# A change to a kernel

A Trainium2 kernel in raw Bass. Each change is traced through the code before it is run; then its result is given, and at the end why.

## The inputs

From the reference program:

~~~python
kernel_name = 'mk_xattn_ffn_d2_seqx_r4_f7cc3b'
~~~

The reference program's inputs, by name, type and shape:

~~~text
x: float32 [4, 512, 256]
ctx_1024: float32 [4, 512, 256]
mask_1x1xSxS_fk0: float32 [1, 1, 512, 512]
mask_Bx1x1xS_ff1: float32 [4, 1, 1, 512]
L0_xattn_wq1: float32 [256, 256]
L0_xattn_bq1: float32 [256]
L0_xattn_wk1: float32 [256, 256]
L0_xattn_bk1: float32 [256]
L0_xattn_wv1: float32 [256, 256]
L0_xattn_bv1: float32 [256]
L0_xattn_wo1: float32 [256, 256]
L0_xattn_bo1: float32 [256]
L0_xattn_wq2: float32 [256, 256]
L0_xattn_bq2: float32 [256]
L0_xattn_wk2: float32 [256, 256]
L0_xattn_bk2: float32 [256]
L0_xattn_wv2: float32 [256, 256]
L0_xattn_bv2: float32 [256]
L0_xattn_wo2: float32 [256, 256]
L0_xattn_bo2: float32 [256]
L0_xattn_w_ff1: float32 [256, 1024]
L0_xattn_b_ff1: float32 [1024]
L0_xattn_w_ff2: float32 [1024, 256]
L0_xattn_b_ff2: float32 [256]
L0_xattn_g1: float32 [256]
L0_xattn_be1: float32 [256]
L0_xattn_g2: float32 [256]
L0_xattn_be2: float32 [256]
L0_xattn_g3: float32 [256]
L0_xattn_be3: float32 [256]
L0_ffn_weight_q: int8 [256, 256]
L0_ffn_weight_scale: float32 [256]
L0_ffn_bias: float32 [256]
L1_xattn_wq_w: float32 [256, 256]
L1_xattn_wq_b: float32 [256]
L1_xattn_wk_w: float32 [256, 256]
L1_xattn_wk_b: float32 [256]
L1_xattn_wv_w: float32 [256, 256]
L1_xattn_wv_b: float32 [256]
L1_xattn_dense_w: float32 [256, 256]
L1_xattn_dense_b: float32 [256]
L1_ffn_router_w: float32 [16, 256]
L1_ffn_gate_up_w: float32 [16, 256, 512]
L1_ffn_down_w: float32 [16, 256, 256]
L1_ffn_shared_gate_w: float32 [512, 256]
L1_ffn_shared_up_w: float32 [512, 256]
L1_ffn_shared_down_w: float32 [256, 512]
~~~

## The kernel

This version passes the check below. Parts that the changes do not touch are left out, as marked.

~~~python
import itertools
from contextlib import ExitStack
import concourse.bass as bass
from concourse import mybir
ALU = mybir.AluOpType
ACT = mybir.ActivationFunctionType
AX = mybir.AxisListType
F32 = mybir.dt.float32
BF16 = mybir.dt.bfloat16
I8 = mybir.dt.int8
I32 = mybir.dt.int32
U32 = mybir.dt.uint32
B, S, D, H = 4, 512, 256, 16
DEPTH = D // H
P = 128
QT = S // P
KD = D // P
DFF = 1024
FT = DFF // P
NE, EH = 16, 256
SH = 512
HG = 4
NG = H // HG
NPAIR = 6
RUNS = ((0, 3, 0), (3, 2, 1), (5, 1, 2))
STACK = DEPTH * NPAIR
ROWS = STACK + 3
ATT = 3
LEAD = 7
AV_AT = 2
UNITS = NG * QT
NS, NT, NM = 2, 2, 3
MAGIC = 1.5 * 2.0 ** 23
CAST = 1.0 / DEPTH ** 0.5
NEG = -1.0e9 / CAST
TT = B * QT
HT = SH // P
TOPK = 2
TILES = 48
SLOTS = B * S
# ... lines 41 to 47 stand in the diff
def group_order():
    streams = [[(n, g) for g in range(NG)] for n in range(NB)]
    masked, cross = streams[2] + streams[3], streams[B] + streams[B + 1]
    mixed = []
    for kind in "MUMUMUMUMMUMUMUU":
        mixed.append((masked if kind == "M" else cross).pop(0))
    return streams[0] + streams[1] + mixed + sum(streams[B + 2:], [])
GROUPS = group_order()
POS = {pair: i for i, pair in enumerate(GROUPS)}
ALL = QT * len(GROUPS)
BEGIN = {pair: FIRST + QT * i for pair, i in POS.items()}
START = tuple(BEGIN[n, 0] for n in range(NB))
SLACK = {0: 0, 2: 0, 3: 0}
TIGHT = {B: 4.25}
LOADED = {(B, 0): 2}
END = tuple(BEGIN[n, NG - 1] + LEAD + QT - 1 for n in range(NB))
VALUES, BEFORE = {}, {}
for _n in sorted(range(NB), key=lambda n: START[n]):
    _until = [max((END[m] for m in VALUES if VALUES[m] == i), default=-1) for i in range(2)]
    VALUES[_n] = _until.index(min(_until))
    BEFORE[_n] = max((m for m in BEFORE if VALUES[m] == VALUES[_n]), key=lambda m: END[m], default=None)
def batch_order():
    early, late, at = {}, {}, {}
    def put(where, step, *ops):
        where.setdefault(step, []).extend(ops)
    def halves(*op):
        return (*op, 0), (*op, 1)
    def quarters(*op):
        return [(*op, t) for t in range(QT)]
    def place(step, *ops, apart=0):
        for i, op in enumerate(ops):
            at.setdefault(round(HG * step) + apart * i, []).append(op)
    def column(step, n, what, m, lag=0.5):
        gap = 2 if n < MIXED else 1
        place(step, *halves("col", n, what, m), apart=gap)
        place(step + gap / HG, ("head", n, what, m))
        place(step + lag + (gap - 1) / HG, ("cut", n, what, m))
    def turned(step, p, i):
        place(step, *halves("turn", p, i), apart=1)
        place(step + 0.25, *halves("hT", p, i), apart=1)
    def attended(e, n, i):
        p = n % B
        place(e - 0.5, *halves("attT", n), apart=1)
        place(e - 0.25, *halves("aT", n), apart=1)
        if n < MIXED:
            for half in range(2):
                place(e + 0.25 + half, *halves("out", n, half), apart=2)
                place(e + 1 + half, ("add", n, half))
            e += 0.5
        else:
            for half in range(2):
                place(e + 0.25 + half / 2, *halves("out", n, half), apart=1)
                place(e + 0.75 + half / 2, ("add", n, half))
        place(e + 1.5, *halves("stats", p, i), apart=1)
        place(e + 2.25, *quarters("apply", p, i), apart=1)
    for n, first in enumerate(START):
# ... lines 104 to 106 left out
        if a == 0:
# ... lines 108 to 123 left out
            else:
                s = first - 15
                place(s - 6, ("in", p))
                place(s, *halves("stats", p, 0), apart=1)
                place(s + 1.25, *quarters("apply", p, 0), apart=1)
                place(s + 2.75, *halves("turn", p, 0), apart=2)
                place(s + 3, *halves("hT", p, 0), apart=2)
                place(s + 3.5, *halves("res", p, 0), apart=2)
# ... lines 132 to 134 left out
                place(s + 1.5, *quarters("fill", p, 0), apart=3)
                place(first - 6, ("mask", p, 1))
                place(first - 3, *quarters("fill", p, 1), apart=3)
                for half in range(2):
                    step = (first - 3.25 if p < 2 else free) + half
                    place(step, *halves("v", n, half), apart=2)
                    place(step + 0.75, ("val", n, half))
        else:
            e = END[n - B] + 4 + SLACK.get(n - B, 3)
            attended(e, n - B, a)
            place(e + 3.75, *halves("affine", p, a), apart=1)
            turned(e + 5.25, p, a)
            place(e + 5.75, *halves("res", p, a), apart=1)
# ... lines 148 to 152 left out
            for half in range(2):
                step = max(free, first - 0.25) + 1.5 * half
                gap = 2 if n < MIXED else 1
                place(step, *halves("v", n, half), apart=gap)
                place(step + (gap + 1) / HG, ("val", n, half))
            if a == 2:
# ... lines 159 to 166 left out
                place(f + 10.5, *halves("stats", p, 3), apart=1)
                place(f + 11.5, *quarters("apply", p, 3), apart=1)
                for t, step in enumerate((12.5, 13, 13.25, 13.5)):
                    place(f + step, ("norm", p, t))
                place(f + 14.25, *halves("stats", p, 4), apart=1)
                place(f + 15.25, *quarters("apply", p, 4), apart=1)
                place(f + 16.5, ("amax", p))
                place(f + 16.5, *halves("res", p, 4), apart=1)
# ... lines 175 to 181 left out
                place(f + 20, *halves("i8add", p), apart=1)
                place(f + 20.5, *halves("stats", p, 5), apart=1)
                place(f + 21.5, *quarters("apply", p, 5), apart=1)
                turned(f + 22.5, p, 5)
                place(f + 23, *halves("res", p, 5), apart=1)
# ... lines 187 to 191 left out
        if a == 2:
# ... lines 193 to 204 left out
            else:
                for m, step in enumerate((1, 2.25, 4.5, 5.5)):
                    place(e + step, ("gate", 0, m), ("up", 0, m))
                for m, step in enumerate((1.5, 3, 5, 6)):
                    place(e + step, ("swish", 0, m))
# ... lines 210 to 245 left out
    if kind in ("turn", "attT", "i8T", "logits", "rank", "gate", "up"):
        return [(kind, *at)]
    if kind in ("col", "v", "out", "ff1"):
        return [(kind, *at[0:-1])] if at[-1] == 0 else []
    if kind in ("ff2", "down"):
        return [(kind, *at[0:2])] if not any(at[2:]) else []
    if kind in ("max", "oT"):
# ... lines 253 to 255 left out
    if kind in ("col", "v", "out", "ff1"):
# ... lines 257 to 262 left out
def jobs_read(kind, *at):
    read_by_act = {"hT": "turn", "aT": "attT", "relu": "ff1", "swish": "gate"}
    if kind in read_by_act:
# ... lines 266 to 271 left out
    if kind in made:
# ... lines 273 to 276 left out
        return "dve", [("down", *at)]
    if kind == "hid":
        return "dve", [("up", *at)]
    if kind == "minus":
        return "act", [("max", *at)]
    if kind == "merge":
        return "dve", [("oT", *at)]
    return "dve", []
ORDER = batch_order()
JOB = {name: j for j, name in enumerate(job for op in ORDER for job in jobs_done(*op))}
READ = {}
for _engine in ("act", "dve"):
    for _op in ORDER:
        if jobs_read(*_op)[0] == _engine:
            for _job in jobs_read(*_op)[1]:
                READ[_job] = (_engine, 1 + sum(e == _engine for e, _ in READ.values()))
BANK, PAST = {}, {}
_free, _last = list(range(NM)), {}
for _op in ORDER:
    for _job in jobs_made(*_op):
        assert _free, _op
        BANK[_job] = _free.pop(0)
        PAST[_job] = _last.get(BANK[_job])
        _last[BANK[_job]] = _job
    for _job in jobs_read(*_op)[1]:
        _free.append(BANK[_job])
PART = {op[1:]: j for j, op in enumerate(op for op in ORDER if op[0] == "cut")}
def build(nc, x, ctxT, am, amT, pmrow, pmcol, wqkv, wo, bqk, brow, bff1, wff1, wff2, wi8,
# ... lines 305 to 311 stand in the diff
        return lasting.enter_context(nc.sbuf_tensor(name, shape, dt))
    cnt = held("cnt", [P, NE], F32)
    identf = held("identf", [P, P], F32)
    acc = held("acc", [P, TT, D], F32)
    tags = held("tags", [P, TT, 2, 2], F32)
    slot = held("slot", [P, TT, 2], U32)
    mask0 = held("mask0", [P, 2 * QT, S], F32)
    hT_last = [held(f"hT{p}", [P, KD, S], F32) for p in range(EARLY_SHARED, B)]
    tagged = lasting.enter_context(nc.semaphore("tagged"))
    s_gu = mask0[:, 0:QT, :].rearrange("p (i k) n -> p i k n", i=2)
    s_dn = mask0[:, QT:QT + 2, :].rearrange("p a (b n) -> p (a b) n", n=D)
    swish = mask0[:, QT + 2:QT + 4, :]
    with ExitStack() as phase:
        def sb(name, shape, dt):
            return phase.enter_context(nc.sbuf_tensor(name, shape, dt))
        def sbs(name, shape, dt, count=B):
            return [sb(f"{name}{p}", shape, dt) for p in range(count)]
        def sem(name):
            return phase.enter_context(nc.semaphore(name))
        def sems(name, count=B):
            return [sem(f"{name}{p}") for p in range(count)]
        identb = sb("identb", [P, P], BF16)
        blank = sb("blank", [P, 2 * KD * DEPTH], F32)
        w_qkv = sb("w_qkv", [P, ATT, 3, KD, D], F32)
        w_o = sb("w_o", [P, ATT, KD, D], F32)
        w_i8 = sb("w_i8", [P, KD * D // 4], I32)
        w_i8b = sb("w_i8b", [P, KD, D], BF16)
# ... lines 339 to 342 left out
        b_row = sb("b_row", [P, NROW, D], F32)
# ... lines 344 to 349 left out
        before = sb("before", [P, P], BF16)
        R = [acc[:, p * QT:(p + 1) * QT, :] for p in range(B)]
        T = sbs("T", [P, QT, D], F32)
        hT = sbs("hT", [P, KD, S], F32, EARLY_SHARED) + hT_last
# ... lines 354 to 361 left out
        hid = [ff_h[:, HT * p:HT * (p + 1), :] for p in range(EARLY_SHARED)]
# ... lines 363 to 392 left out
        bank = [phase.enter_context(nc.psum_tensor(f"bank{i}", [P, 512], F32)) for i in range(8)]
        bankS, bankT, bankO, bankM = bank[0:NS], bank[NS:NS + NT], bank[NS + NT], bank[NS + NT + 1:]
# ... lines 395 to 445 left out
        EARLY, LATE = 2 * 16, 4 * 16
        ON_DVE = [n < B and (n >= PE_STREAMS or j != PE_MASKED) for n, _ in GROUPS for _ in range(QT) for j in range(HG)]
# ... lines 448 to 451 left out
        with nc.Block() as block:
            @block.sync
            def _(sp):
# ... lines 455 to 527 left out
                def turned(p):
                    sp.wait_ge(hn_ready[p], NORMS)
                    sp.dma_start(t_scr[p].rearrange("(t p) n -> p t n", p=P), T[p][:, :, :]).then_inc(row_out, 16)
                def shared_weights():
                    read_done(sp, ("ff2", B - 1, 1))
                    for i, w in enumerate((sgT, suT)):
                        sp.dma_start(s_gu[:, i, :, :], w.rearrange("(k p) n -> p k n", p=P)).then_inc(shared_in, 16)
                    sp.dma_start(s_dn, sdT.rearrange("(k p) n -> p k n", p=P)).then_inc(shared_in, 16)
                for kind, *at in ORDER:
# ... lines 537 to 555 left out
                    elif kind == "blank":
                        sp.wait_ge(consts_pool, 10)
                        sp.dma_start(tag_scr.rearrange("(p q) c -> p (q c)", p=P)
                                     .rearrange("p (q c) -> p q c", c=2 * KD * DEPTH),
                                     blank[:, :].unsqueeze(1)
                                     .broadcast_to([P, NE * SLOTS // P // (KD * DEPTH), 2 * KD * DEPTH]))\
# ... lines 562 to 576 left out
            def _(pool):
                pool.memset(identf[:, :], 0.0).then_inc(consts_pool, 1)
                pool.memset(identb[:, :], 0.0).then_inc(consts_pool, 1)
                pool.wait_ge(consts_pool, 2)
                for m in (identf, identb):
                    pool.affine_select(out=m[:, :], in_=m[:, :], compare_op=ALU.not_equal, fill=1.0, base=0,
                                       pattern=[[-1, P]], channel_multiplier=1).then_inc(consts_pool, 1)
                pool.iota(iota_e[:, :], [[1, NE]], base=0, channel_multiplier=0,
                          allow_small_or_imprecise_dtypes=True).then_inc(consts_pool, 1)
# ... lines 586 to 589 left out
                pool.affine_select(out=before[:, :], in_=ones_b[:, :], compare_op=ALU.is_gt, fill=0.0, base=0,
                                   pattern=[[1, P]], channel_multiplier=-1).then_inc(consts_pool, 1)
                pool.memset(blank[:, :], NOWHERE).then_inc(consts_pool, 1)
                pool.iota(tags[:, :, :, 0], [[P, TT], [0, 2]], base=0, channel_multiplier=1,
                          allow_small_or_imprecise_dtypes=True).then_inc(consts_pool, 1)
                links = [0]
                def link(ins):
                    links[0] += 1
                    ins.then_inc(pchain, 1)
                    pool.wait_ge(pchain, links[0])
                def root(p, i):
                    pool.wait_ge(ve_ready[p], i + 1)
                    pool.tensor_scalar(shift[p][:, :], mv[p][:, :, 0], -1.0, 0.0, ALU.mult, ALU.add)
# ... lines 603 to 605 left out
                    pool.tensor_tensor(shift[p][:, :], shift[p][:, :], rstd[p][:, :], ALU.mult)\
                        .then_inc(rstd_ready[p], 1)
                def cut(n, what, m):
# ... lines 609 to 611 left out
                    link(pool.tensor_scalar(s[:, 1, :], r, 1.0, 0.0, ALU.mult, ALU.add))
                    pool.tensor_tensor(s[:, 2, :], r, s[:, 1, :], ALU.subtract).then_inc(part_ready, 1)
                def minus(i):
# ... lines 615 to 618 left out
                    link(pool.tensor_scalar(MR[:, i % 2, 0, :], r, 1.0, 0.0, ALU.mult, ALU.add))
                    link(pool.tensor_tensor(r, r, MR[:, i % 2, 0, :], ALU.subtract))
                    link(pool.tensor_scalar(MR[:, i % 2, 1, :], r, 1.0, 0.0, ALU.mult, ALU.add))
                    pool.tensor_tensor(MR[:, i % 2, 2, :], r, MR[:, i % 2, 1, :], ALU.subtract)\
                        .then_inc(mr_ready, 1)
                def norm(p, t):
                    pool.wait_ge(hn_ready[p], 4)
                    if (p, t) == (0, 0):
                        pool.wait_ge(late_in, LATE)
                    link(pool.tensor_tensor(T[p][:, t, :], T[p][:, t, :], b_row[:, GAIN + 2, :], ALU.mult))
                    pool.tensor_tensor(T[p][:, t, :], T[p][:, t, :], b_row[:, BETA + 2, :], ALU.add)\
                        .then_inc(norm_ready, 1)
                def quantise(p):
                    pool.wait_ge(xrec_ready, p + 1)
                    for t in range(QT):
                        ins = pool.tensor_scalar(T[p][:, t, :], T[p][:, t, :], xrec[:, t:t + 1], MAGIC,
                                                 ALU.mult, ALU.add)
                    ins.then_inc(grid_ready, 1)
                def step_of(p):
                    pool.wait_ge(amax_ready, p + 1)
                    pool.tensor_scalar(xscale[p][:, :], amax[:, :], 1e-6, 1.0 / 127.0, ALU.max, ALU.mult)\
                        .then_inc(xscale_ready, 1)
                def masks(p, i, t):
                    if t == 0:
# ... lines 643 to 645 left out
                        link(pool.tensor_scalar(col, col, -1.0, 0.0, ALU.mult, ALU.add))
                    m = mb[p % 2][:, QT * i + t, :]
                    if i == 0:
                        link(pool.tensor_tensor(m, m, pm_row[:, :], ALU.mult))
                        ins = pool.tensor_scalar(m, m, 1.0, NEG, ALU.add, ALU.mult)
                        if t == QT - 1:
                            ins.then_inc(mask_ready[0], 1)
                    else:
                        link(pool.tensor_scalar(m, m, pm_col[p][:, t:t + 1], 1.0, ALU.mult, ALU.add))
                        pool.tensor_scalar(m, m, NEG, 0.0, ALU.mult, ALU.add).then_inc(mask_ready[1], 1)
                def affine(p, i, half):
                    if (p, i) == (0, 1):
                        pool.wait_ge(late_in, LATE)
                    pool.wait_ge(hn_ready[p], i + 1)
                    rows = R[p][:, 2 * half:2 * half + 2, :]
                    for op, row_of in ((ALU.mult, GAIN), (ALU.add, BETA)):
                        ins = pool.tensor_tensor(rows, rows, b_row[:, row_of + i - 1, :].unsqueeze(1)
                                                 .broadcast_to([P, 2, D]), op)
                        if op is ALU.mult:
# ... lines 665 to 667 left out
                def residual(p, i, half):
# ... lines 669 to 675 left out
                    rows = R[p][:, 2 * half:2 * half + 2, :]
                    ins = pool.tensor_tensor(rows, rows, b_row[:, row_of, :].unsqueeze(1)
                                             .broadcast_to([P, 2, D]), ALU.add)
                    if half:
                        ins.then_inc(res_ready[p], 1)
                def dispatch(p, t):
                    pool.wait_ge(route_ready[p], 1)
                    pool.wait_ge(blanked, 16)
                    for k in range(2):
                        pool.indirect_dma_start(tag_scr, bass.IndirectOffsetOnAxis(slot[:, p * QT + t, k:k + 1], 0),
# ... lines 686 to 708 left out
            def _(act):
                def read(name, dst, func=ACT.Identity, **kw):
# ... lines 711 to 715 left out
                def column(n, what, m):
# ... lines 717 to 720 left out
                    act.activation(parts[:, j % 2, 0, :], bankM[BANK[("col", n, what, m)]][:, :], ACT.Identity,
# ... lines 722 to 729 left out
                def normalise(p, i, t):
# ... lines 731 to 733 left out
                    ins = act.activation(dst[:, t, :], src[:, t, :], ACT.Identity,
# ... lines 735 to 759 left out
                for kind, *at in ORDER:
# ... lines 761 to 768 left out
                    elif kind == "round":
                        p = at[0]
                        act.wait_ge(clamped, p + 1)
                        act.activation(xq[p], T[p][:, :, :], ACT.Identity, bias=minus_magic[:, 0:1])\
# ... lines 773 to 785 left out
                    elif kind == "swish":
                        p, m = at
                        i = p * HT + m
                        if i >= 2:
                            read_done(act, ("up", (i - 2) // HT, (i - 2) % HT))
                        read(("gate", p, m), (swish[:, i % 2, :],), ACT.Silu)
# ... lines 792 to 797 left out
            def _(pe):
# ... lines 799 to 802 left out
                def turn(kind, src, *at):
                    kd = at[-1]
                    m = bank_free((kind, *at))
                    for t in range(QT):
                        ins = pe.transpose(m[:, t * P:(t + 1) * P], src[:, t, kd * P:(kd + 1) * P], identf[:, :])
# ... lines 808 to 815 left out
                def tokens(name, half, src, w, nk, which=(0, 1), ks=None):
                    b = bank_free(name)
                    for i in which:
                        t = 2 * half + i
                        for k in ks or range(nk):
                            ins = pe.matmul(b[:, i * D:(i + 1) * D], src[:, k, t * P:(t + 1) * P], w[:, k, :],
# ... lines 822 to 841 left out
                def score_t(u, j):
# ... lines 843 to 857 left out
                    on_pe = n < PE_STREAMS and j == PE_MASKED
                    if on_pe:
                        if g == 0:
                            pe.wait_ge(mask_ready[1], QT * n + kt + 1)
                        pe.matmul(bankT[e % NT][:, :], identf[:, :], mb[n % 2][:, QT + kt, :],
# ... lines 863 to 884 left out
                def maxima_turned(i):
                    m = bank_free(("max", i))
                    pe.wait_ge(s_read, (i + 1) * HG * QT)
                    pe.transpose(m[0:HG * QT, 0:P], Mx[:, i % 2, :, :].rearrange("p h t -> p (h t)"),
                                 identf[:, :]).then_inc(m_full, 1)
                def output_turned(i):
                    m = bank_free(("oT", i))
                    pe.wait_ge(o_read, i + 1)
                    for t in range(QT):
                        ins = pe.transpose(m[:, t * P:(t + 1) * P],
                                           oT[:, i % 2, t * P:(t + 1) * P], identf[:, :])
# ... lines 896 to 898 left out
                for kind, *at in ORDER:
# ... lines 900 to 916 left out
                    elif kind == "col":
                        n, what, m, kd = at
                        if n == B:
                            pe.wait_ge(late_in, LATE)
# ... lines 921 to 925 left out
                    elif kind == "out":
                        n, half, i = at
                        if n == 0 and half == 0:
                            pe.wait_ge(late_in, LATE)
# ... lines 930 to 940 left out
                    elif kind in ("gate", "up"):
# ... lines 942 to 944 left out
                        columns((kind, *at), s_gu[:, ("gate", "up").index(kind), :, :], hT[p], at[1])
                    elif kind == "down":
                        read_done(pe, ("up", p, HT - 1))
                        tokens(("down", *at[0:2]), at[1], hid[p], s_dn, HT, (at[2],))
# ... lines 949 to 977 left out
            def _(dve):
                links = [0]
                def link(ins):
                    links[0] += 1
                    ins.then_inc(chain, 1)
                    dve.wait_ge(chain, links[0])
# ... lines 984 to 989 left out
                def statistics(p, i, half):
# ... lines 991 to 993 left out
                    if i == 4:
                        dve.wait_ge(norm_ready, QT * p + 2 * half + 2)
                        dve.wait_ge(again_in[p], 16)
                        rows = slice(2 * half, 2 * half + 2)
                        link(dve.tensor_tensor(R[p][:, rows, :], R[p][:, rows, :], T[p][:, rows, :], ALU.add))
# ... lines 999 to 1019 left out
                def first_mask():
                    dve.wait_ge(pm_in[0], 32)
                    link(dve.tensor_scalar(pm_row[:, :], pm_row[:, :], -1.0, None, ALU.mult))
                    dve.wait_ge(mask_in[0][0], 16)
                    for qt in range(QT):
                        m = mb[0][:, qt, :]
                        link(dve.tensor_tensor(m, m, pm_row[:, :], ALU.mult))
                        ins = dve.tensor_scalar(m, m, 1.0, NEG, ALU.add, ALU.mult)
# ... lines 1028 to 1037 left out
                def take_values(n, half):
# ... lines 1039 to 1043 left out
                    for i in range(2):
                        ins = dve.tensor_tensor(V[VALUES[n]][:, 2 * half + i, :, 0:DEPTH],
                                                m[:, i * D:(i + 1) * D].rearrange("p (h d) -> p h d", h=H),
# ... lines 1047 to 1080 left out
                def merge(i):
# ... lines 1082 to 1085 left out
                    ins = dve.tensor_tensor(o.rearrange("p t (h c) -> p t h c", h=HG), m[:, :, :, 0:DEPTH],
                                            rsum[:, i % 2, :, :].unsqueeze(3).broadcast_to([P, QT, HG, DEPTH]),
                                            ALU.mult)
# ... lines 1089 to 1095 left out
                def blanks():
                    dve.memset(cnt[:, :], 0.0)
# ... lines 1098 to 1100 left out
                def hidden(p, m):
                    i = p * HT + m
                    e = swish[:, i % 2, :]
                    read_done(dve, ("gate", p, m))
                    left(dve.tensor_tensor(hid[p][:, m, :], bank_of(("up", p, m))[:, :], e, ALU.mult), ("up", p, m))
                for kind, *at in ORDER:
# ... lines 1107 to 1148 left out
                    elif kind == "i8add":
                        half = at[1]
                        m = bank_of(("i8", p, half))
                        for i in range(2):
                            t = 2 * half + i
                            ins = dve.scalar_tensor_tensor(out=T[p][:, t, :], in0=m[:, i * D:(i + 1) * D],
                                                           scalar=xscale[p][:, t:t + 1], in1=b_row[:, I8S, :],
                                                           op0=ALU.mult, op1=ALU.mult)
# ... lines 1157 to 1159 left out
                        rows = slice(2 * half, 2 * half + 2)
                        link(dve.tensor_tensor(R[p][:, rows, :], T[p][:, rows, :], R[p][:, rows, :], ALU.add))
# ... lines 1162 to 1173 left out
                        dve.wait_ge(top_ready[p], 1)
                        for t in range(QT):
                            ins = dve.max_index(topi[:, t, :], top[:, t, :], lg[:, t, :])
                        link(ins)
                        link(dve.tensor_copy(route[p][:, :, 0:2], topi[:, :, 0:2]))
                        for t in range(QT):
                            for k in range(2):
                                ins = dve.tensor_scalar(sel[p % 2][:, k, t, :], iota_e[:, :], route[p][:, t, k:k + 1],
                                                        None, ALU.is_equal)
                        link(ins)
                        dve.tensor_tensor(both[p % 2][:, :, :], sel[p % 2][:, 0, :, :], sel[p % 2][:, 1, :, :],
                                          ALU.add).then_inc(both_ready[p], 1)
                    elif kind == "route":
                        dve.wait_ge(gate_sem[p], 1)
                        link(dve.tensor_scalar(gate_e[p][:, :, :], gate_e[p][:, :, :], 1.0, None, ALU.add))
                        dve.reciprocal(tags[:, p * QT:(p + 1) * QT, :, 1], gate_e[p][:, :, :])
                        m = bank_of(("rank", p))[:, 0:(QT + 1) * NE].rearrange("p (t e) -> p t e", e=NE)
                        link(dve.tensor_tensor(ranks[:, :, :], m[:, 0:QT, :],
                                               cnt[:, :].unsqueeze(1).broadcast_to([P, QT, NE]), ALU.add))
                        ins = dve.tensor_tensor(cnt[:, :], m[:, QT, :], cnt[:, :], ALU.add)
                        left(ins, ("rank", p))
                        read_done(dve, ("rank", p))
                        link(dve.tensor_tensor(sel[p % 2][:, :, :, :], sel[p % 2][:, :, :, :],
                                               ranks[:, :, :].unsqueeze(1).broadcast_to([P, 2, QT, NE]), ALU.mult))
                        link(dve.tensor_reduce(route[p][:, :, 2:4].rearrange("p t k -> p k t"), sel[p % 2][:, :, :, :],
                                               AX.X, ALU.add))
                        link(dve.scalar_tensor_tensor(out=slotf[:, :, :], in0=route[p][:, :, 0:2], scalar=float(SLOTS),
                                                      in1=route[p][:, :, 2:4], op0=ALU.mult, op1=ALU.add))
# ... lines 1202 to 1223 stand in the diff
        ones_e = sb("ones_e", [P, NE], F32)
        ntile = sb("ntile", [P, NE], F32)
        end = sb("end", [P, NE], F32)
        past = sb("past", [1, TILES, NE], F32)
        texp = sb("texp", [1, TILES], F32)
        gone = sb("gone", [P, NE], F32)
        gone_tiles = sb("gone_tiles", [P, NE], F32)
        which = sb("which", [P, 1], F32)
        before_it = sb("before_it", [P, 1], F32)
        table_row = sb("table_row", [P, 1], U32)
# ... lines 1234 to 1239 stand in the diff
        xT = sb("xT", [P, 3, KD, P], F32)
# ... lines 1241 to 1247 stand in the diff
        row_ready = sem("row_ready")
        table_in = sem("table_in")
        table_turned = sem("table_turned")
        token_ready = sem("token_ready")
        up_full = sem("up_full")
        sg_done = sem("sg_done")
        hid_done = sem("hid_done")
# ... lines 1255 to 1261 stand in the diff
        sg_ready = sem("sg_ready")
        h_ready = sem("h_ready")
        hT_full = sem("hT_full")
# ... lines 1265 to 1294 stand in the diff
                          allow_small_or_imprecise_dtypes=True).then_inc(consts, 1)
# ... lines 1296 to 1306 stand in the diff
                                        bass.IndirectOffsetOnAxis(table_row[0:TILES, 0:1], 0),
# ... lines 1308 to 1328 stand in the diff
                    act.wait_ge(up_full, n + 1)
                    if n >= 2:
                        act.wait_ge(hid_done, n - 1)
                    act.activation(sg[:, n % 2, :], bank[(n % 2) * 2][:, :], ACT.Silu).then_inc(sg_done, 1)
                for s in range(TILES + 2):
                    if s < TILES:
                        act.wait_ge(gu_full, s + 1)
                        if s >= 2:
                            act.wait_ge(h_ready, s - 1)
                        act.activation(sgt[:, s % 2, :], bank[2 + s % 2][:, 0:EH], ACT.Silu).then_inc(sg_ready, 1)
# ... lines 1339 to 1351 stand in the diff
                    pe.wait_ge(hid_done, HT * (c + 1))
                    for t in range(QT):
                        n = c * QT + t
                        if n >= 4:
                            pe.wait_ge(y_read, n - 3)
                        if n == 2 * QT - 1:
                            pe.wait_ge(token_ready, 1)
                        for k in range(HT):
                            ins = pe.matmul(bank[4 + n % 4][:, 0:D], hid[:, c % 2, k, t * P:(t + 1) * P],
                                            s_dn[:, k, :], start=(k == 0), stop=(k == HT - 1))
                        ins.then_inc(y_full, 1)
                def turn_table():
                    pe.wait_ge(table_in, 16)
                    pe.wait_ge(y_read, QT)
                    for i in range(2):
                        ins = pe.transpose(bank[7][:, i * TILES:(i + 1) * TILES], table[:, :, i],
                                           identf[0:TILES, 0:TILES])
                    ins.then_inc(table_turned, 1)
                for c in range(LATE):
                    for m in range(HT):
                        n = c * HT + m
                        if n >= 2:
                            pe.wait_ge(hid_done, n - 1)
                        for i in range(2):
                            for k in range(KD):
                                ins = pe.matmul(bank[(n % 2) * 2 + i][:, :], s_gu[:, i, k, m * P:(m + 1) * P],
                                                hT_last[c][:, k, :], start=(k == 0), stop=(k == KD - 1))
                        ins.then_inc(up_full, 1)
                        if c and m == 0:
# ... lines 1381 to 1389 stand in the diff
                        ins = pe.transpose(bank[s % 2][:, k * P:(k + 1) * P], xr[:, s % NX, k * P:(k + 1) * P],
                                           identf[:, :])
                    ins.then_inc(xT_full, 1)
                def turn_hidden(s):
                    pe.wait_ge(h_ready, s + 1)
                    if s >= 2:
                        pe.wait_ge(hT_read, s - 1)
                    for k in range(EH // P):
                        ins = pe.transpose(bank[4 + s % 2][:, k * P:(k + 1) * P], ht[:, s % 2, k * P:(k + 1) * P],
                                           identf[:, :])
                    ins.then_inc(hT_full, 1)
                def gate_up_product(s, e):
                    pe.wait_ge(xT_read, s + 1)
                    if s >= 2:
                        pe.wait_ge(h_ready, s - 1)
                    for k in range(KD):
                        ins = pe.matmul(bank[2 + s % 2][:, :], xT[:, s % 3, k, :],
                                        w_gu[:, bass.ds(e, 1), k, :].rearrange("p a n -> p (a n)"),
                                        start=(k == 0), stop=(k == KD - 1))
                    ins.then_inc(gu_full, 1)
                def down_product(s, e):
                    pe.wait_ge(hT_read, s + 1)
                    if s >= 2:
                        pe.wait_ge(yt_read, s - 1)
                    for k in range(EH // P):
                        ins = pe.matmul(bank[6 + s % 2][:, 0:D], hTt[:, s % 2, k, :],
# ... lines 1416 to 1425 stand in the diff
                        expert.append(pe.value_load(tile_expert[0:1, s:s + 1], min_val=0, max_val=NE - 1))
# ... lines 1427 to 1432 stand in the diff
                        down_product(s - 2, expert[s - 2])
            @block.vector
            def _(dve):
                links = [0]
                def link(ins):
                    links[0] += 1
                    ins.then_inc(chain2, 1)
                    dve.wait_ge(chain2, links[0])
                def places():
                    link(dve.memset(ones_e[:, :], 1.0))
                    link(dve.tensor_scalar(ntile[:, :], cnt[:, :], 1.0 / P, (P - 1.0) / (2 * P), ALU.mult, ALU.add))
                    link(dve.tensor_scalar(ntile[:, :], ntile[:, :], MAGIC, None, ALU.add))
# ... lines 1445 to 1451 stand in the diff
                    link(dve.tensor_reduce(before_it[:, :], gone_tiles[:, :], AX.X, ALU.add))
                    link(dve.scalar_tensor_tensor(out=which[:, :], in0=which[:, :], scalar=float(SLOTS // P),
                                                  in1=iota_p[:, :], op0=ALU.mult, op1=ALU.add))
                    dve.tensor_tensor(table_row[:, :], which[:, :], before_it[:, :], ALU.subtract).then_inc(row_ready, 1)
                def tile_experts():
                    link(dve.tensor_tensor(past[:, :, :], iota_t[0:1, :].unsqueeze(2).broadcast_to([1, TILES, NE]),
                                           end[0:1, :].unsqueeze(1).broadcast_to([1, TILES, NE]), ALU.is_ge))
# ... lines 1459 to 1469 stand in the diff
                        n = c * QT + t
                        r = EARLY_SHARED * QT + n
                        dve.wait_ge(y_full, n + 1)
                        dve.tensor_tensor(acc[:, r, :], bank[4 + n % 4][:, 0:D], acc[:, r, :], ALU.add)\
                            .then_inc(y_read, 1)
                places()
                for c in range(LATE):
                    for m in range(HT):
                        n = c * HT + m
                        dve.wait_ge(sg_done, n + 1)
                        dve.tensor_tensor(hid[:, c % 2, m, :], bank[(n % 2) * 2 + 1][:, :], sg[:, n % 2, :],
                                          ALU.mult).then_inc(hid_done, 1)
                        if n == 0:
                            tile_experts()
                        if c and m == 0:
# ... lines 1485 to 1491 stand in the diff
                        dve.wait_ge(gu_full, s - 2)
                    dve.tensor_copy(xT[:, s % 3, :, :].rearrange("p k n -> p (k n)"),
# ... lines 1494 to 1499 stand in the diff
                        dve.wait_ge(hT_full, s - 1)
                    dve.tensor_tensor(ht[:, s % 2, :], bank[2 + s % 2][:, EH:2 * EH], sgt[:, s % 2, :],
                                      ALU.mult).then_inc(h_ready, 1)
                    if s + 2 < TILES:
                        read_rows(s + 2)
                    dve.wait_ge(hT_full, s + 1)
                    if s >= 2:
                        dve.wait_ge(yt_full, s - 1)
                    dve.tensor_copy(hTt[:, s % 2, :, :].rearrange("p k n -> p (k n)"),
                                    bank[4 + s % 2][:, 0:EH]).then_inc(hT_read, 1)
def kernel(**inputs):
    import numpy as np
    import concourse.bacc as bacc
    from concourse.bass_utils import run_bass_kernel_spmd as run
    t = {k: np.asarray(v) for k, v in inputs.items()}
    L0, L1 = "L0_xattn_", "L1_xattn_"
    def chunks(w):
        return w.reshape(-1, P, w.shape[1]).transpose(1, 0, 2)
    qkv = [[t[L0 + f"w{c}{n}"] for c in "qkv"] for n in (1, 2)] + [[t[L1 + f"w{c}_w"].T for c in "qkv"]]
    wqkv = np.concatenate([chunks(w) for ws in qkv for w in ws], axis=1)
    wo = np.concatenate([chunks(w) for w in (t[L0 + "wo1"], t[L0 + "wo2"], t[L1 + "dense_w"].T)], axis=1)
    bqk = np.concatenate([t[n].reshape(KD, P).T for n in (
        L0 + "bq1", L0 + "bk1", L0 + "bq2", L0 + "bk2", L1 + "wq_b", L1 + "wk_b")], axis=1)
    brow = np.stack([t[n] for n in (
        L0 + "bv1", L0 + "bv2", L1 + "wv_b", L0 + "bo1", L0 + "bo2", L1 + "dense_b", L0 + "b_ff2",
        L0 + "g1", L0 + "g2", L0 + "g3", L0 + "be1", L0 + "be2", L0 + "be3",
        "L0_ffn_weight_scale", "L0_ffn_bias")])
# ... lines 1527 to 1538 left out
    args = [nc.dram_tensor(k, a.shape, mybir.dt.from_np(a.dtype), kind="ExternalInput").ap()
            for k, a in arrays.items()]
    args.append(nc.dram_tensor("out_0", (B, S, D), F32, kind="ExternalOutput").ap())
    build(nc, *args)
    return run(nc, [arrays], core_ids=[0]).results[0]["out_0"]
~~~

## The check

Each version is built for the chip and then run in the instruction-level simulator with its race detector on. The run must end, and the outputs must be finite and agree with the reference within bounds. A version can fail by a data race, a semaphore race, a deadlock, NaN or inf, wrong values, a read of memory that it has not written, or a refusal by the build. The simulator fills memory that was never written with NaN and refuses most reads of bytes that still belong to an earlier tile.

## Change 1, to the kernel above

~~~diff
--- before.py
+++ after.py
@@ -41,7 +41,7 @@
 NOWHERE = 4.0 * SLOTS
 EARLY_SHARED = 1
 PE_MASKED = 3
-PE_STREAMS = 2
+PE_STREAMS = 4
 NB = 3 * B
 FIRST = 8
 MIXED = B + 2
@@ -305,7 +305,6 @@
           routerT, gate_up, down, sgT, suT, sdT, out):
     t_scr = nc.dram_tensor("t_scr", [B, S, D], F32, kind="Internal").ap()
     tag_scr = nc.dram_tensor("tag_scr", [NE * SLOTS, 2], F32, kind="Internal").ap()
-    sums = nc.dram_tensor("sums", [SLOTS + P, D], F32, kind="Internal").ap()
     stack_scr = nc.dram_tensor("stack_scr", [NB, 2, H, DEPTH, NPAIR, S], BF16, kind="Internal").ap()
     lasting = ExitStack()
     def held(name, shape, dt):
@@ -1202,22 +1201,21 @@
                         if p == 0:
                             dve.wait_ge(consts_pool, 11)
                         dve.tensor_copy(slot[:, p * QT:(p + 1) * QT, :], slotf[:, :, :]).then_inc(route_ready[p], 1)
-    experts(nc, cnt, identf, acc, tags, slot, hT_last, s_gu, s_dn, swish, tagged, t_scr, tag_scr, sums,
+    experts(nc, cnt, identf, acc, tags, slot, hT_last, s_gu, s_dn, swish, tagged, t_scr, tag_scr,
             gate_up, down, out)
-def experts(nc, cnt, identf, acc, tags, slot, hT_last, s_gu, s_dn, sg, tagged, t_scr, tag_scr, sums,
+def experts(nc, cnt, identf, acc, tags, slot, hT_last, s_gu, s_dn, sg, tagged, t_scr, tag_scr,
             gate_up, down, out):
     with ExitStack() as phase:
         def sb(name, shape, dt):
             return phase.enter_context(nc.sbuf_tensor(name, shape, dt))
         def sem(name):
             return phase.enter_context(nc.semaphore(name))
-        NX = 8
-        NY = 4
+        NX = 24
+        ROWS_SEM = 8
         LATE = B - EARLY_SHARED
         w_gu = sb("w_gu", [P, NE, KD, 2 * EH], F32)
         w_dn = sb("w_dn", [P, NE, EH // P, D], F32)
         tile_expert = sb("tile_expert", [1, TILES], I32)
-        nobody = sb("nobody", [P, 1], F32)
         hid = sb("hid2", [P, 2, HT, S], F32)
         iota_t = sb("iota_t", [1, TILES], F32)
         iota_p = sb("iota_p", [P, 1], F32)
@@ -1234,6 +1232,9 @@
         table = sb("table", [TILES, P, 2], F32)
         tag = sb("tag", [P, TILES], F32)
         gate = sb("gate", [P, TILES], F32)
+        first_of = sb("first_of", [1, TILES], F32)
+        landed = sb("landed", [1, TILES + 2], F32)
+        landings = sb("landings", [1, TILES], I32)
         home = sb("home", [P, TILES], U32)
         token = sb("token", [P, TILES], U32)
         xr = sb("xr", [P, NX, D], F32)
@@ -1241,7 +1242,7 @@
         sgt = sb("sgt", [P, 2, EH], F32)
         ht = sb("ht", [P, 2, EH], F32)
         hTt = sb("hTt", [P, 2, EH // P, P], F32)
-        yt = sb("yt", [P, NY, D], F32)
+        yt = sb("yt", [P, 2, D], F32)
         bank = [phase.enter_context(nc.psum_tensor(f"ebank{i}", [P, 512], F32)) for i in range(8)]
         w_in = sem("w_in")
         consts = sem("consts")
@@ -1255,7 +1256,7 @@
         y_full = sem("y_full")
         y_read = sem("y_read")
         chain2 = sem("chain2")
-        xr_in = [sem(f"xr_in{i}") for i in range(NX)]
+        xr_in = [sem(f"xr_in{i}") for i in range(ROWS_SEM)]
         xT_full = sem("xT_full")
         xT_read = sem("xT_read")
         gu_full = sem("gu_full")
@@ -1265,30 +1266,34 @@
         hT_read = sem("hT_read")
         yt_full = sem("yt_full")
         yt_read = sem("yt_read")
+        sum_out = [sem(f"sum_out{i}") for i in range(2)]
         rows_out = sem("rows_out")
-        sum_out = sem("sum_out")
-        stored = sem("stored")
+        landings_ready = sem("landings_ready")
+        apart = sem("apart")
         tokens_of = t_scr.rearrange("b s n -> (b s) n")
         table_of = tag_scr.rearrange("(r q) c -> r (q c)", q=P)
-        PARTS = 4
-        whole = sums[0:SLOTS].rearrange("(i r c) n -> i r (c n)", i=PARTS, r=P)
-        result = out.rearrange("b s n -> (b s) n").rearrange("(i r c) n -> i r (c n)", i=PARTS, r=P)
+        sums = out.rearrange("b s n -> (b s) n")
         with nc.Block() as block:
             @block.sync
             def _(sp):
                 for n in range(NE):
                     sp.dma_start(w_gu[:, n, :, :], gate_up[n].rearrange("(k p) n -> p k n", p=P)).then_inc(w_in, 16)
                     sp.dma_start(w_dn[:, n, :, :], down[n].rearrange("(k p) n -> p k n", p=P)).then_inc(w_in, 16)
-                sp.dma_start(sums[SLOTS:SLOTS + P], acc[:, 0, :]).then_inc(rows_out, 16)
-                o = sums[0:SLOTS].rearrange("(b t p) n -> b p t n", b=B, p=P)
+                o = out.rearrange("b (t p) n -> b p t n", p=P)
                 for b in range(B):
                     if b >= EARLY_SHARED:
                         sp.wait_ge(y_read, (b - EARLY_SHARED + 1) * QT)
                     sp.dma_start(o[b], acc[:, b * QT:(b + 1) * QT, :]).then_inc(rows_out, 16)
-                sp.wait_ge(sum_out, 16 * TILES)
-                for i in range(0, PARTS, 2):
-                    sp.dma_start(result[i], whole[i]).then_inc(stored, 16)
-                sp.wait_ge(stored, 16 * PARTS)
+                sp.wait_ge(landings_ready, 1)
+                for s in range(1, TILES):
+                    last = sum_out[(s - 1) % 2]
+                    if s <= 2:
+                        sp.wait_ge(last, 16)
+                    else:
+                        sp.wait_ge(last, sp.value_load(landings[0:1, s:s + 1], min_val=16, max_val=8 * TILES))
+                    sp.sem_inc(apart, 1)
+                for i in range(2):
+                    sp.wait_ge(sum_out[i], 16 * (TILES // 2))
             @block.gpsimd
             def _(pool):
                 pool.iota(iota_t[:, :], [[1, TILES]], base=0, channel_multiplier=0,
@@ -1296,11 +1301,13 @@
                 pool.iota(iota_p[:, :], [[0, 1]], base=0, channel_multiplier=1,
                           allow_small_or_imprecise_dtypes=True).then_inc(consts, 1)
                 pool.memset(table[:, :, :], NOWHERE).then_inc(consts, 1)
+                pool.iota(landed[0:1, 1:TILES + 1], [[16, TILES // 2], [0, 2]], base=0, channel_multiplier=0,
+                          allow_small_or_imprecise_dtypes=True).then_inc(consts, 1)
                 for t in range(TT - QT, TT):
                     for k in range(2):
                         pool.indirect_dma_start(tag_scr, bass.IndirectOffsetOnAxis(slot[:, t, k:k + 1], 0),
                                                 tags[:, t, k, :], None).then_inc(tagged, 16)
-                pool.wait_ge(consts, 3)
+                pool.wait_ge(consts, 4)
                 pool.wait_ge(row_ready, 1)
                 pool.wait_ge(tagged, 32 * TT)
                 pool.indirect_dma_start(table[:, :, :].rearrange("s p c -> s (p c)"), None, table_of,
@@ -1308,21 +1315,24 @@
                                         bounds_check=NE * SLOTS // P - 1, oob_is_err=False).then_inc(table_in, 16)
                 pool.wait_ge(token_ready, 1)
                 def rows(s):
+                    if s >= ROWS_SEM:
+                        pool.wait_ge(xr_in[s % ROWS_SEM], 16 * (s // ROWS_SEM))
                     if s >= NX:
                         pool.wait_ge(xT_full, s - NX + 1)
                     pool.indirect_dma_start(xr[:, s % NX, :], None, tokens_of,
-                                            bass.IndirectOffsetOnAxis(token[:, s:s + 1], 0)).then_inc(xr_in[s % NX], 16)
+                                            bass.IndirectOffsetOnAxis(token[:, s:s + 1], 0)).then_inc(xr_in[s % ROWS_SEM], 16)
                 for s in range(NX):
                     rows(s)
-                pool.wait_ge(rows_out, 16 * (B + 1))
+                pool.wait_ge(rows_out, 16 * B)
                 for s in range(TILES):
+                    if s:
+                        pool.wait_ge(apart, s)
                     pool.wait_ge(yt_read, s + 1)
-                    if s:
-                        pool.wait_ge(sum_out, 16 * s)
                     pool.indirect_dma_start(sums, bass.IndirectOffsetOnAxis(home[:, s:s + 1], 0),
-                                            yt[:, s % NY, :], None, compute_op=ALU.add).then_inc(sum_out, 16)
-                    if s + NX < TILES:
-                        rows(s + NX)
+                                            yt[:, s % 2, :], None, bounds_check=SLOTS - 1, oob_is_err=False,
+                                            compute_op=ALU.add).then_inc(sum_out[s % 2], 16)
+                    if s % 2 == 0 and NX + s // 2 < TILES:
+                        rows(NX + s // 2)
             @block.scalar
             def _(act):
                 for n in range(LATE * HT):
@@ -1339,13 +1349,10 @@
                     if s >= 2:
                         n = s - 2
                         act.wait_ge(yt_full, n + 1)
-                        if n >= NY:
-                            act.wait_ge(sum_out, 16 * (n - NY + 1))
-                        act.activation(yt[:, n % NY, :], bank[6 + n % 2][:, 0:D], ACT.Identity,
+                        if n >= 2:
+                            act.wait_ge(sum_out[n % 2], 16 * (n // 2))
+                        act.activation(yt[:, n % 2, :], bank[6 + n % 2][:, 0:D], ACT.Identity,
                                        scale=gate[:, n:n + 1]).then_inc(yt_read, 1)
-                act.wait_ge(sum_out, 16 * TILES)
-                for i in range(1, PARTS, 2):
-                    act.dma_start(result[i], whole[i]).then_inc(stored, 16)
             @block.tensor
             def _(pe):
                 def down_products(c):
@@ -1381,9 +1388,8 @@
                             down_products(c - 1)
                         if c == 1 and m == 1:
                             turn_table()
-                down_products(LATE - 1)
                 def turn_rows(s):
-                    pe.wait_ge(xr_in[s % NX], 16 * (s // NX + 1))
+                    pe.wait_ge(xr_in[s % ROWS_SEM], 16 * (s // ROWS_SEM + 1))
                     if s >= 2:
                         pe.wait_ge(xT_read, s - 1)
                     for k in range(KD):
@@ -1416,10 +1422,11 @@
                                         w_dn[:, bass.ds(e, 1), k, :].rearrange("p a n -> p (a n)"),
                                         start=(k == 0), stop=(k == EH // P - 1))
                     ins.then_inc(yt_full, 1)
+                pe.wait_ge(hid_done, LATE * HT - 1)
                 turn_rows(0)
                 turn_rows(1)
+                down_products(LATE - 1)
                 pe.wait_ge(w_in, 32 * NE)
-                pe.wait_ge(y_read, LATE * QT)
                 expert = []
                 for s in range(TILES + 2):
                     if s < TILES:
@@ -1427,6 +1434,8 @@
                         gate_up_product(s, expert[s])
                     if s + 2 < TILES:
                         turn_rows(s + 2)
+                    if s == 1:
+                        pe.wait_ge(y_read, LATE * QT)
                     if 0 <= s - 1 < TILES:
                         turn_hidden(s - 1)
                     if s >= 2:
@@ -1445,7 +1454,6 @@
                     link(dve.tensor_scalar(ntile[:, :], ntile[:, :], -MAGIC, None, ALU.add))
                     link(dve.tensor_tensor_scan(end[:, :], ones_e[:, :], ntile[:, :], 0.0, ALU.mult, ALU.add))
                     dve.wait_ge(consts, 2)
-                    dve.tensor_scalar(nobody[:, :], iota_p[:, :], float(SLOTS), None, ALU.add)
                     link(dve.tensor_scalar(gone[:, :], end[:, :], iota_p[:, 0:1], None, ALU.is_le))
                     dve.tensor_reduce(which[:, :], gone[:, :], AX.X, ALU.add)
                     link(dve.tensor_tensor(gone_tiles[:, :], gone[:, :], ntile[:, :], ALU.mult))
@@ -1459,11 +1467,16 @@
                     link(dve.tensor_reduce(texp[:, :], past[:, :, :], AX.X, ALU.add))
                     link(dve.tensor_scalar(texp[:, :], texp[:, :], NE - 1.0, None, ALU.min))
                     link(dve.tensor_copy(tile_expert[:, :], texp[:, :]))
+                    dve.wait_ge(consts, 4)
+                    link(dve.tensor_tensor(first_of[:, 1:TILES], texp[:, 1:TILES], texp[:, 0:TILES - 1], ALU.not_equal))
+                    link(dve.scalar_tensor_tensor(out=first_of[:, 1:TILES], in0=first_of[:, 1:TILES], scalar=16.0,
+                                                  in1=landed[:, 1:TILES], op0=ALU.mult, op1=ALU.add))
+                    dve.tensor_copy(landings[:, 1:TILES], first_of[:, 1:TILES]).then_inc(landings_ready, 1)
                 def addresses():
                     dve.wait_ge(table_turned, 1)
                     dve.tensor_copy(gate[:, :], bank[7][:, TILES:2 * TILES])
                     link(dve.tensor_copy(tag[:, :], bank[7][:, 0:TILES]))
-                    dve.tensor_scalar(home[:, :], tag[:, :], nobody[:, 0:1], None, ALU.min)
+                    dve.tensor_copy(home[:, :], tag[:, :])
                     dve.tensor_scalar(token[:, :], tag[:, :], SLOTS - 1.0, None, ALU.min).then_inc(token_ready, 1)
                 def add_shared(c):
                     for t in range(QT):
@@ -1485,7 +1498,6 @@
                             add_shared(c - 1)
                         if c == 1 and m == 1:
                             addresses()
-                add_shared(LATE - 1)
                 def read_rows(s):
                     dve.wait_ge(xT_full, s + 1)
                     if s >= 3:
@@ -1494,6 +1506,7 @@
                                     bank[s % 2][:, 0:D]).then_inc(xT_read, 1)
                 read_rows(0)
                 read_rows(1)
+                add_shared(LATE - 1)
                 for s in range(TILES):
                     dve.wait_ge(sg_ready, s + 1)
                     if s >= 2:
~~~

### Trace

1. The diff, hunk by hunk:
   - `PE_STREAMS` goes from 2 to 4, which moves the masks of n=2,3 with j=3 to PE.
   - The internal DRAM tensor `sums` and its parameter go. `sums` becomes a view of `out`.
   - `NX` goes from 8 to 24 slots of `xr`. `ROWS_SEM = 8` sets the `xr_in` semaphores. `NY` goes and `yt` has 2 slots. `nobody` goes.
   - `first_of`, `landed` and `landings` are new. `sum_out` becomes two semaphores; `landings_ready` and `apart` are new; `stored` goes.
   - SP stores `acc` to `out`, then paces scatters through `apart`.
   - Pool gets an iota of `landed`, new waits in `rows`, the scatter with a bounds check, and a new refill rate `rows(NX + s // 2)`.
   - ACT waits on `sum_out[n % 2]`, and its final stores go.
   - PE: `turn_rows` waits by `ROWS_SEM`; `down_products(LATE-1)` follows `turn_rows(0/1)`; the `y_read` wait moves to s==1.
   - DVE: computes `landings`; `home` is a copy; `add_shared(LATE-1)` follows `read_rows(1)`.

2. `PE_STREAMS`. With n=2,3 PE executes `pe.wait_ge(mask_ready[1], QT * n + kt + 1)` at g==0, then reads `mb[n % 2]`. For n=3, kt=3 the count is 16, and pool increments `mask_ready[1]` once for each of 4 tiles of 4 batches, which is 16. It is reachable. The slot is released by lines left out, and nothing printed contradicts them.

3. Space in the expert phase, in KiB per partition: `w_gu` 64, `w_dn` 32, `hid2` 16, `acc` 16, `mask0` 16, `hT_last` 12, `xr` 24, `xT` 3, `past` 3, `sgt`, `ht`, `hTt`, `yt` 2 each, `table` 1, small ones about 3. That is about 198 against the roughly 208 usable by the Trainium skill's SBUF page. It fits by more than 5 KiB.

4. `landings`. The iota gives `landed[s] = 16*((s-1)//2)`: s=1,2 give 0, s=3 gives 16, s=47 gives 368. With the expert change flag, s=47 reaches 384, which is `max_val = 8 * TILES`; s=3 is at least 16, the `min_val`. DVE waits `consts` 4 before reading `landed`, and SP waits `landings_ready`. All bytes 1..47 are written before they are read.

5. Can scatter s overlap an unfinished scatter with the same token? For a new expert, SP waits until s-1 has landed. Scatter s-2 is covered elsewhere: ACT writes `yt[:, s % 2, :]` only after `sum_out[s % 2] >= 16*(s//2)`, exactly s-2 landed, and pool waits `yt_read >= s+1`. Within one expert a token occurs once, so s-1 and s touch different rows. The accumulate hazard that the Trainium skill's DMA page describes is kept off. Each `sum_out` has one DMA in flight at a time, so its count is clean too.

6. Padding. `home` holds 8192 for empty rows, beyond `SLOTS - 1 = 2047`, so these are dropped; `token` is capped at 2047. `rows_out` is awaited at 64, four stores of 16, before the first scatter. Closed.

7. The early turns. `pe.wait_ge(hid_done, 11)` means n=10 was consumed, and n=10 used banks 0 and 1, the banks of `turn_rows(0)` and `turn_rows(1)`. n=11 sits in banks 2 and 3; `down_products(2)` waits `hid_done` 12 before `gate_up_product(0)` writes bank 2. `turn_hidden(0)` writes bank 4 at s=1, after `y_read` 12. DVE performs `read_rows(0)`, `read_rows(1)`, then the additions, the order PE produces them. No cycle here.

8. `xr_in`. `rows(s)` first waits `xr_in[s % 8] >= 16*(s//8)`, so row tile s-8 has landed and each semaphore carries one DMA in flight. For s=24, `xT_full >= 1` frees slot 0. The slot reuse is ordered.

9. Does the new refill rate keep up with PE? Pool issues `rows(24 + s//2)` only after scatter s, for even s: scatter 0 gives 24, scatter 2 gives 25, scatter 20 gives 34, scatter 46 gives 47. PE consumes one row tile per trip: trip s turns row tile s+2. Row tile 24+j is turned in trip 22+j, whereas its issue follows scatter 2j, which needs `down_product(2j)` in trip 2j+2.
   - j=0: issue needs trip 2, use in trip 22. Fine.
   - j=10: issue needs trip 22, use in trip 32. Fine.
   - j=19: row tile 43 needs scatter 38, trip 40; used in trip 41. Fine.
   - j=20: row tile 44 needs scatter 40, hence `down_product(40)` in trip 42; it is used in trip 42 as well.

10. The order inside trip 42 decides. The printed sequence is `gate_up_product(s, ...)`, `if s + 2 < TILES: turn_rows(s + 2)`, `turn_hidden(s - 1)`, then `down_product(s - 2, ...)`. `turn_rows(44)` therefore comes before `down_product(40)`. It waits `xr_in[44 % 8] = xr_in[4] >= 16*(5+1) = 96`. Row tiles 4, 12, 20, 28, 36 give 80; the last 16 come only from `rows(44)`.

11. The other side: `rows(44)` stands after scatter 40 on pool. Pool waits `yt_read >= 41`. ACT gives the 41st `yt_read` for n=40 after `act.wait_ge(yt_full, 41)`. The 41st `yt_full` comes from `down_product(40)`, behind the blocked `turn_rows(44)` in PE's program. Could another call issue row tile 44? The prologue issues 0..23 and the loop has a single call site with 24 + s//2 = 44 only at s=40. No timing changes that. The cycle PE → pool → ACT → PE is closed.

12. Pool has issued scatters 0..39 by then, so SP stalls too, and DVE stalls for `turn_hidden(41)`, which stands behind the blocked `turn_rows(44)` in PE's program, with no path around. The old code issued row tile s+8 after scatter s, used in trip s+6 against trip s+2, and so had slack.

13. Weighing. The addresses, scatter ordering, bank moves and space all close. The refill loses one trip of lead for every two tiles and is exhausted at row tile 44, on every schedule and any routing. The forecast is a hang in the expert loop at trip 42.

Verdict before the run: it deadlocks (chance of passing: 3 in 100).

### Result

The version deadlocked.

~~~text
DeadlockException: Deadlock detected!
simulate(): machine quiescent with 5 timeline(s) still parked — deadlock:
  Core 0: PE waits for PL, PL waits for ACT, ACT waits for PE.
  Core 0: PE is stuck at I-17748 (EventSemaphore, just before kernel.py:1396): xr_in4 (Sem216) is 80 and must be >= 96. PL I-15202 (DMACopy, kernel.py:1322) would add 16, but comes 4 instructions after I-15196, where PL is stuck.
  Core 0: PL is stuck at I-15196 (RegisterMove, just before kernel.py:1331): yt_read (Sem228) is 40 and must be >= 41. ACT I-15536 (Activation, kernel.py:1354) would add 1, but comes 1 instruction after I-15535, where ACT is stuck; 7 more instructions would add to it.
  Core 0: ACT is stuck at I-15535 (EventSemaphore, just before kernel.py:1354): yt_full (Sem227) is 40 and must be >= 41. PE I-17770 (Matmult, kernel.py:1421) would add 1, but comes 10 instructions after I-17748, where PE is stuck; 7 more instructions would add to it.
  Core 0: DVE is stuck at I-18510 (EventSemaphore, just before kernel.py:1521): hT_full (Sem225) is 41 and must be >= 42. PE I-17754 (Matmult, kernel.py:1404) would add 1, but comes 5 instructions after I-17748, where PE is stuck; 6 more instructions would add to it.
  Core 0: SP is stuck at I-14721 (EventSemaphore, just before kernel.py:1293): sum_out0 (Sem229) is 320 and must be >= 336. PL I-15197 (DMACopy, kernel.py:1331) would add 16, but comes 1 instruction after I-15196, where PL is stuck; 3 more instructions would add to it.
~~~

## Trying a fix

Steps 9 to 11 found it: PE's `xr_in4` at 80 of 96 lacks `rows(44)`; Pool's `yt_read` at 40 of 41 stands before scatter 40; ACT's `yt_full` at 40 of 41 awaits `down_product(40)`. The refill must advance one row tile per scatter.

~~~diff
--- before.py
+++ after.py
@@ -1332,6 +1332,6 @@
                                             yt[:, s % 2, :], None, bounds_check=SLOTS - 1, oob_is_err=False,
                                             compute_op=ALU.add).then_inc(sum_out[s % 2], 16)
-                    if s % 2 == 0 and NX + s // 2 < TILES:
-                        rows(NX + s // 2)
+                    if s + NX < TILES:
+                        rows(s + NX)
             @block.scalar
             def _(act):
~~~

Row tile 24 + j now follows scatter j, which needs trip j + 2, and is turned in trip 22 + j: a constant lead of 20 trips. Scatters 0 to 23 issue tiles 24 to 47 once each. The `xT_full` and `xr_in` waits in `rows` still guard the slots and counts, and no space is added. Scatters 0 to 39 were issued without a reported race; the remaining risk is a fault in the last trips or final values. Chance of passing: 93 in 100.

The patched version passed the check.

The pass confirms that PE's row wait is now met through tile 47, with ordering and final values clean in the simulator; the patched version was not run on a chip. The patch cures the fault, giving up the change's spacing of one refill per two scatters. "The refill must advance one row tile per scatter" is too strong: any schedule that issues each tile before the trip that turns it would do, as long as the `xT_full` and `xr_in` waits in `rows` can be met where it is issued.

## Why change 1 failed

The deciding rule is in the code: each engine's program passes its waits in order, so an increment that stands behind a cycle of such waits never comes. Before the change `rows(s + NX)` followed every scatter, which kept a constant lead of four trips. A chip would hang too (not run): the Trainium skill's page on debugging hangs lists an unsatisfiable set of semaphore waits as a cause.

The trace in hindsight. The forecast was right. Step 9 decided it, and steps 10 and 11 closed the cycle with the values that the message prints. Step 12's forecast that SP and DVE stall also matches.

Step 13 misstates the rate at which the lead shrinks, "one trip of lead for every two tiles". Row tile 24+j is issued in trip 2j+2 and turned in trip 22+j, so the lead is 20-j: one trip is lost for each tile, or for every two scatters. The end at row tile 44 is unaffected.

Step 2 rested on left-out lines for the release of the `mb` slots. The patched version keeps that part, the scatter pacing of steps 4 and 5, the bank moves of step 7 and the semaphores of step 8, so its simulator pass settles those doubts for the check.

To carry over. When a prefetch refill is issued more rarely than its consumer takes entries, write the refill index and the consumer's index as functions of the trip, in program order, and test the inequality up to the last tile. A first and middle trip can look ample while the lead shrinks to nothing near the end.
